# A change to a kernel

A Trainium2 kernel in raw Bass. Each change is traced through the code before it is run; then its result is given, and at the end why.

## The inputs

From the reference program:

~~~python
kernel_name = 'mk_adaln_d1_jaxref_r4_b2df3d'
~~~

The reference program's inputs, by name, type and shape:

~~~text
L0_attn_x: float32 [2, 2048, 256]
L0_attn_Wq: float32 [256, 256]
L0_attn_bq: float32 [256]
L0_attn_Aq: float32 [8, 256]
L0_attn_Bq: float32 [256, 8]
L0_attn_Wk: float32 [256, 256]
L0_attn_bk: float32 [256]
L0_attn_Ak: float32 [8, 256]
L0_attn_Bk: float32 [256, 8]
L0_attn_Wv: float32 [256, 256]
L0_attn_bv: float32 [256]
L0_attn_Av: float32 [8, 256]
L0_attn_Bv: float32 [256, 8]
L0_attn_Wo: float32 [256, 256]
L0_attn_bo: float32 [256]
L0_attn_Ao: float32 [8, 256]
L0_attn_Bo: float32 [256, 8]
L0_ffn_gate_w: float32 [8, 256]
L0_ffn_shared_gate: float32 [512, 256]
L0_ffn_shared_up: float32 [512, 256]
L0_ffn_shared_down: float32 [256, 512]
L0_ffn_r_gate: float32 [8, 512, 256]
L0_ffn_r_up: float32 [8, 512, 256]
L0_ffn_r_down: float32 [8, 256, 512]
L0_c: float32 [2, 256]
L0_wmod: float32 [256, 1536]
~~~

## The kernel

This version passes the check below. Parts that the changes do not touch are left out, as marked.

~~~python
from contextlib import ExitStack
import numpy as np
import concourse.bass as bass
from concourse import mybir
F32 = mybir.dt.float32
BF16 = mybir.dt.bfloat16
U32 = mybir.dt.uint32
ALU = mybir.AluOpType
ACT = mybir.ActivationFunctionType
AX = mybir.AxisListType
P = 128
B, S, D = 2, 2048, 256
H, DH = 16, 16
R = 8
LORA_SCALE = 2.0
F, E = 512, 8
T = B * S
HALF = D // P
FC = F // P
CH = 512
NCH = T // CH
CPB = S // CH
TPC = CH // P
NT = T // P
KT = S // P
NH = B * H
ROWS = 6 * DH
NTILE = NT + E - 1
NSLOT = NTILE * P
ZERO = 3
EPS = 1e-5
AHEAD = 2
Q_RUNS = ((0, 0, 3), (3, 0, 2), (5, 0, 1))
K_RUNS = ((0, 0, 3), (3, 1, 2), (5, 2, 1))
# ... lines 35 to 45 stand in the diff
        eng.wait_ge(semaphore, n)
class Region:
    def __init__(self, nc, start, end):
        self.nc, self.at, self.end = nc, start, end
    def __call__(self, name, shape, dt=F32):
        size = int(np.prod(shape[1:])) * (2 if dt == BF16 else 4)
        t = self.nc.alloc_sbuf_tensor_at(name, shape, dt, offset=self.at)
        self.at += -(-size // 32) * 32
        assert self.at <= self.end, name
        return t
class Steps:
    def __init__(self, eng, sem):
        self.eng, self.sem, self.count, self.loop = eng, sem, 0, None
    def __call__(self, ins):
        ins.then_inc(self.sem, 1)
        self.count += 1
        self.eng.wait_ge(self.sem, self.count if self.loop is None else self.loop + self.count)
    def turns(self, index, per):
        self.loop, self.first = index * per, self.count
    def close(self, trips, per):
        assert self.count == self.first + per, (self.count, self.first, per)
        self.count, self.loop = self.first + trips * per, None
def buffers(name, shape, dt, region, n=2):
    return [region(f"{name}{i}", shape, dt) for i in range(n)]
def block_kernel(nc, io, out):
    with ExitStack() as ctx:
        names = {}
        def sem(name):
            names[name] = ctx.enter_context(nc.semaphore(name))
            return names[name]
        ps = ctx.enter_context(nc.psum_tensor("ps", [P, 8, 512], F32))
        def scratch(name, shape, dt=F32):
            return nc.dram_tensor(name, shape, dt, kind="Internal").ap()
        qk_dram = scratch("qk_parts", (2, 3, B * D, S), BF16)
        o_dram = scratch("head_out", (NH, P, CH))
# ... lines 81 to 95 stand in the diff
        rowmod = held("rowmod", [P, B, 4, D])
        gbo = held("gbo", [P, B, D])
        wgT = held("wgT", [P, HALF, F])
        wuT = held("wuT", [P, HALF, F])
        wdT = held("wdT", [P, FC, D])
# ... lines 101 to 107 stand in the diff
        v_all = r("v_all", [P, NT, D])
        order = ((NH - 2) % NB, (NH - 3) % NB, (NH - 1) % NB)
        vs = {n: r(f"vs{n}", [P, KT, 32]) for n in order[:2]}
# ... lines 111 to 143 left out
        rest = buffers("rest", [P, CH], F32, Region(nc, prob_at, experts_at), UQ)
        r = Region(nc, experts_at, top)
# ... lines 146 to 152 stand in the diff
        for u in range(2):
            o_in.append(r(f"o_in{u}", [P, HALF, CH]))
            l_in.append(r(f"l_in{u}", [P, HALF, CH]))
            x_in.append(r(f"x_in{u}", [P, TPC, D]))
        x1 = buffers("x1", [P, TPC, D], F32, r)
        h2 = buffers("h2", [P, TPC, D], F32, r)
        h2Tc = buffers("h2Tc", [P, HALF, CH], F32, r)
# ... lines 160 to 173 stand in the diff
        tcmp = r("tcmp", [P, 40, E])
        tile_f = r("tile_f", [P, 40])
        tile_e = r("tile_e", [P, 40], U32)
        sc_x = buffers("sc_x", [P, XW], F32, r, NSC)
        sc_ix = buffers("sc_ix", [P, 1], U32, r, NSC)
        route_end = r.at
        sgate = buffers("sgate", [P, CH], F32, r)
# ... lines 181 to 198 stand in the diff
        s_eps = sem("s_eps")
        s_const = sem("s_const")
# ... lines 201 to 223 left out
        s_ones = sem("s_ones")
# ... lines 225 to 235 left out
        s_zero = sem("s_zero")
# ... lines 237 to 249 left out
        s_h2st = [sem(f"s_h2st{u}") for u in range(2)]
        s_h2_free = sem("s_h2_free")
# ... lines 252 to 257 stand in the diff
        s_sig = sem("s_sig")
        s_scx = [sem(f"s_scx{u}") for u in range(NSC)]
        s_scat = [sem(f"s_scat{u}") for u in range(NSC)]
# ... lines 261 to 263 left out
        s_gu_free = sem("s_gu_free")
        s_y = sem("s_y")
# ... lines 266 to 293 stand in the diff
        rows = lambda dram, t, n: dram[bass.ds(t * P, n * P), :].rearrange("(t p) d -> p t d", p=P)
        def root(act, g):
            act.wait_ge(s_var, g + 1)
            act.activation(std[:], mv[:, :, 1], ACT.Sqrt, bias=eps[:, 0:1]).then_inc(s_std, 1)
        def normalize(dve, step, g, u, nth):
            dve.wait_ge(s_x[u], 16 * (nth + 1))
# ... lines 300 to 308 left out
            wait(dve, s_xn_free, g - 1)
# ... lines 310 to 313 left out
        def setup_sync(sp):
            for u in range(2):
                sp.dma_start(x_t[u][:], rows(io["x"], u * TPC, TPC)).then_inc(s_x[u], 16)
            for dst, src in sync_loads:
                sp.dma_start(dst[:], src).then_inc(s_const, 16)
            for dst, name in ((wgT, "wgT"), (wuT, "wuT"), (wdT, "wdT")):
                sp.dma_start(dst[:], io[name]).then_inc(s_shared, 16)
# ... lines 321 to 328 left out
        def setup_tensor(pe):
            pe.wait_ge(s_const, CONST)
            for m in range(4):
                for k in range(HALF):
                    mm = pe.matmul(ps[:, m, k * D:(k + 1) * D], loA[:, m, k * P:(k + 1) * P], loB[:, m, :],
                                   start=True, stop=True)
            mm.then_inc(s_lora, 1)
            pe.wait_ge(s_csilu, 1)
            for v in range(2 * HALF):
                for k in range(HALF):
                    mm = pe.matmul(ps[:, 4, v * B:(v + 1) * B], wmod[:, k, v * P:(v + 1) * P], cS[:, k, :],
                                   start=(k == 0), stop=(k == 1))
            mm.then_inc(s_mcol, 1)
            pe.wait_ge(s_crow, 1)
            pe.wait_ge(s_weff, 1)
            for b in range(B):
                for c in range(2):
                    for k in range(HALF):
                        mm = pe.matmul(ps[:, 2 * b + c, :], cB[:, k, b, :],
                                       wmod[:, k, (c + 1) * 512:(c + 2) * 512], start=(k == 0), stop=(k == 1))
            mm.then_inc(s_mrow, 1)
# ... lines 350 to 356 stand in the diff
            dve.wait_ge(s_csilu, 1)
            dve.tensor_copy(cB[:], cS[:].unsqueeze(3).to_broadcast([P, HALF, B, P])).then_inc(s_crow, 1)
            dve.tensor_scalar(bqk[:, 0:2], bqk_in[:, 0:2], 0.25, None, ALU.mult)
# ... lines 360 to 372 left out
        def gates_vector(dve, step):
# ... lines 374 to 382 left out
            dve.tensor_tensor(gbo[:], rowmod[:, :, 0, :], bo_row[:].unsqueeze(1).to_broadcast([P, B, D]), ALU.mult).then_inc(s_gates, 1)
        def project_sync(sp):
            def load(g, u):
                sp.dma_start(x_t[u][:], rows(io["x"], g * TPC, TPC)).then_inc(s_x[u], 16)
            def store(g, b, j):
                for o in range(UQ):
                    half = o % 2
                    sp.wait_ge(s_qf_free, UQ + UQ * g + o + 1)
                    dst = qk_dram[o // 2].rearrange("s (b c) t -> c s b t", b=B)
                    sp.dma_start(dst[half * P:(half + 1) * P, :, bass.ds(b, 1), bass.ds(j * CH, CH)].squeeze(2),
                                 parts[o][:]).then_inc(s_parts[o], 16)
# ... lines 394 to 400 left out
        def project_tensor(pe):
            pe.sem_inc(s_v, 1)
            def turn(g, u):
                pe.wait_ge(s_norm, g + 1)
                pe.wait_ge(s_hT, g)
                for k in range(HALF):
                    for t in range(TPC):
                        mm = pe.transpose(ps[:, k, t * P:(t + 1) * P], xn[u][:, t, k * P:(k + 1) * P], ident[:])
                mm.then_inc(s_xn_free, 1)
            def proj(g, u):
                pe.wait_ge(s_hT, g + 1)
                for o in range(4):
                    pe.wait_ge(s_qbank_free, UQ * g + o + 1)
                    for k in range(HALF):
                        mm = pe.matmul(ps[:, 2 + o % 2, :], wqkv[:, o // 2, k, (o % 2) * P:(o % 2 + 1) * P],
                                       hT[u][:, k, :], start=(k == 0), stop=(k == 1))
                    mm.then_inc(s_unit, 1)
                for t in range(TPC):
                    pe.wait_ge(s_vbank_free, TPC * g + t + 1)
                    for k in range(HALF):
                        mm = pe.matmul(ps[:, 4 + t % 2, 0:D], hT[u][:, k, t * P:(t + 1) * P], wqkv[:, 2, k, :],
# ... lines 422 to 432 left out
        def project_scalar(act):
# ... lines 434 to 443 left out
            def take(g):
                for o in range(UQ):
                    bank, scale = 2 + o % 2, 0.25 if o < 2 else 1.0
                    act.wait_ge(s_unit, UQ * g + o + 1)
                    act.wait_ge(s_qf_free, UQ * g + o + 1)
                    act.activation(qf[o][:], ps[:, bank, :], ACT.Identity, bias=bqk[:, o:o + 1], scale=scale)
                    act.wait_ge(s_parts[o], 16 * (g + 1))
                    act.activation(parts[o][:, 0, :], ps[:, bank, :], ACT.Identity, bias=bqk[:, o:o + 1],
                                   scale=scale).then_inc(s_qbank_free, 1)
# ... lines 453 to 491 left out
        nth = lambda h: h[0] + h[1] // NB
# ... lines 493 to 531 left out
            def turn(h, last):
                if last >= 2:
                    sp.wait_ge(s_score, 2 * KT * num(h))
                    stack(plus(h, 2))
                head_store(plus(h, -1))
                if last >= 1:
                    maxima(plus(h, 1), last == 1)
                if last == 1:
                    fetch_sums(sp, 0)
                    store_inverse(sp, 0)
# ... lines 542 to 559 left out
        def attend_tensor(pe):
# ... lines 561 to 599 left out
            def turn(h, after):
                for kt in range(1, KT + 1 if after else KT):
                    s = (h, kt) if kt < KT else (plus(h, 1), 0)
                    first, who = LEAD + CPB * (kt - 1), plus(h, 1)
                    turns = first == UNITS and after >= 1
# ... lines 605 to 635 left out
        def attend_vector(dve, step):
# ... lines 637 to 640 left out
            def head(h, last=False):
# ... lines 642 to 650 left out
                dve.wait_ge(s_mrows[buf(h)], 32 * (nth(h) + 1))
# ... lines 652 to 655 left out
            dve.sem_inc(s_ring, 1)
            for p in range(NB):
                dve.sem_inc(s_mrows[p], 32)
# ... lines 659 to 667 left out
        def attend_scalar(act):
            act.sem_inc(s_exp_free, AHEAD)
            act.sem_inc(s_hstore, 16)
# ... lines 671 to 677 left out
            def head_copy(n):
                act.wait_ge(s_prob_free, AHEAD + KT * (n + 1))
# ... lines 680 to 689 left out
        def attend_gpsimd(pool, step):
            pool.wait_ge(s_rest, UQ * NCH)
            for p in range(NB):
# ... lines 693 to 699 stand in the diff
                pool.tensor_copy(vs[buf(h)][:, :, 0:DH],
                                 v_all[:, bass.ds(n // H * KT, KT), bass.ds(n % H * DH, DH)]).then_inc(s_vs, 1)
# ... lines 702 to 704 left out
                pool.wait_ge(s_parts[o], 16 * (NCH + 1))
            padded = xs_dram.rearrange("(n p) d -> p n d", p=P)
# ... lines 707 to 712 stand in the diff
                    stage((i, NB + u))
                    dst, name = ((rgT, "rgT"), (ruT, "ruT"), (rdT, "rdT"))[u]
                    pool.dma_start(dst[:, bass.ds(i, 1)], io[name][:, bass.ds(i, 1)]).then_inc(s_expert, 16)
                zero(i)
            for n in range(NB * (E + 1), NH):
                pool.wait_ge(s_prob_free, AHEAD + KT * (n - NB + 1))
                stage((0, n))
                zero(n - NB * (E + 1) + E)
        def merge_load(sp, g, u, b, j):
# ... lines 722 to 728 left out
            sp.dma_start(x_in[u][:], rows(io["x"], g * TPC, TPC)).then_inc(s_oin[u], 16)
        def merge_sync(sp):
            load = lambda *chunk: merge_load(sp, *chunk)
            def store(g, u):
                sp.wait_ge(s_x1, g + 1)
                sp.dma_start(rows(x1_dram, g * TPC, TPC), x1[u][:]).then_inc(s_x1st[u], 16)
                sp.wait_ge(s_h2, g + 1)
                sp.dma_start(rows(h2_dram, g * TPC, TPC), h2[u][:]).then_inc(s_h2st[u], 16)
# ... lines 737 to 742 stand in the diff
            store(0, 0)
            sp.wait_ge(s_x1, 2)
            load(3, 1, 0, 3)
            store(1, 1)
# ... lines 747 to 754 left out
        OUT_BANK = (0, 5)
        def merge_tensor(pe):
            pe.wait_ge(s_exp_free, AHEAD + 2 * KT * NH)
            pe.wait_ge(s_ring, MAXIMA * NH + 1)
            def out_proj(g, u):
                pe.wait_ge(s_on, g + 1)
                wait(pe, s_x1, g - 1)
                for t in range(TPC):
                    for k in range(HALF):
                        mm = pe.matmul(ps[:, OUT_BANK[u] + t // 2, t % 2 * D:(t % 2 + 1) * D], o_in[u][:, k, t * P:(t + 1) * P],
                                       woT[:, k, :], start=(k == 0), stop=(k == 1))
                mm.then_inc(s_op, 1)
            def turn(g, u):
                pe.wait_ge(s_h2, g + 1)
                pe.wait_ge(s_h2T, g + 1)
                for k in range(HALF):
                    for t in range(TPC):
                        mm = pe.transpose(ps[:, 2 + k, t * P:(t + 1) * P], h2[u][:, t, k * P:(k + 1) * P], ident[:])
                mm.then_inc(s_h2_free, 1)
            def route_logits(g, u):
                pe.wait_ge(s_h2T, g + 2)
                pe.wait_ge(s_lg, g + 1)
                for t in range(TPC):
                    for k in range(HALF):
                        mm = pe.matmul(ps[:, 4, t * E:(t + 1) * E], h2Tc[u][:, k, t * P:(t + 1) * P],
                                       gateT[:, k, :], start=(k == 0), stop=(k == 1))
                mm.then_inc(s_lgp, 1)
# ... lines 782 to 791 left out
        def merge_vector(dve, step):
            def divide(g, u, nth):
                dve.wait_ge(s_oin[u], 80 * (nth + 1))
                dve.tensor_tensor(o_in[u][:], o_in[u][:], l_in[u][:], ALU.mult).then_inc(s_on, 1)
            def residual(g, u, nth, b):
                dve.wait_ge(s_op, g + 1)
                dve.wait_ge(s_x1st[u], 16 * (nth + 1))
                step(dve.tensor_tensor(x1[u][:], ps[:, OUT_BANK[u]:OUT_BANK[u] + 2, :].rearrange(
                                           "p c (t d) -> p (c t) d", d=D),
                                       rowmod[:, bass.ds(b, 1), 0, :].to_broadcast([P, TPC, D]), ALU.mult))
                dve.wait_ge(s_xb, g + 1)
                dve.tensor_tensor(x1[u][:], x1[u][:], x_in[u][:], ALU.add).then_inc(s_x1, 1)
                dve.wait_ge(s_x1, g + 1)
                for t in range(TPC):
                    st = dve.bn_stats(stats2[:, t, :], x1[u][:, t, :])
                step(st)
                hold(dve)
                for t in range(TPC):
                    a = dve.bn_aggr(mv2[:, t, :], stats2[:, t, :])
                a.then_inc(s_var2, 1)
# ... lines 812 to 864 left out
        def merge_scalar(act):
# ... lines 866 to 870 left out
            def take(g, u):
                act.wait_ge(s_h2_free, g + 1)
                for k in range(HALF):
                    act.copy(h2T[:, k, bass.ds(g * CH, CH)], ps[:, 2 + k, :])
                    a = act.copy(h2Tc[u][:, k, :], ps[:, 2 + k, :])
                a.then_inc(s_h2T, 1)
            def take_logits(g):
                act.wait_ge(s_lgp, g + 1)
                act.copy(logits[:, bass.ds(TPC * g, TPC), :].rearrange("p t e -> p (t e)"),
                         ps[:, 4, 0:TPC * E]).then_inc(s_lg, 1)
# ... lines 881 to 891 left out
        def route_vector(dve, step):
# ... lines 893 to 927 left out
            step(dve.tensor_tensor(rt[:], rt[:], onehot[:], ALU.mult))
            step(dve.tensor_reduce(rix[:], rt[:], AX.X, ALU.add))
            dve.tensor_copy(slot[:], rix[:])
            step(dve.tensor_tensor(tcmp[:], count40.unsqueeze(2).to_broadcast([P, 40, E]),
                                   p.unsqueeze(1).to_broadcast([P, 40, E]), ALU.is_ge))
# ... lines 933 to 945 stand in the diff
                sp.wait_ge(s_h2st[u], 16 * (NCH // 2 + 1))
                sp.wait_ge(s_x1st[u], 16 * (NCH // 2 + 1))
            def load(g, u):
                sp.dma_start(xr[u][:], rows(x1_dram, g * TPC, TPC)).then_inc(s_xr[u], 16)
            def token_rows(i, u):
                wait(sp, s_scat[u], 16 * i)
                sp.dma_start(sc_x[u][:, 0:D], h2_dram[bass.ds((NSC * i + u) * P, P), :]).then_inc(s_scx[u], 16)
# ... lines 953 to 956 left out
            def store(g, u):
                sp.wait_ge(s_x2, g + 2)
                sp.dma_start(rows(x2_dram, g * TPC, TPC), xr[u][:]).then_inc(s_x2st[u], 16)
            with sp.Fori(0, NCH // 2 - 1) as i:
                for u in range(2):
                    for v in range(NSC):
                        token_rows(2 * i + u + 1, v)
                    store(2 * i + u, u)
                    sp.wait_ge(s_x2st[u], 16 * (i + 1))
# ... lines 966 to 982 stand in the diff
            with pool.Fori(0, NT // NSC) as i:
                step.turns(i, NSC)
                for u in range(NSC):
                    scatter(i, u)
            step.close(NT // NSC, NSC)
        def shared_tensor(pe):
            pe.wait_ge(s_shared, 48)
            pe.sem_inc(s_gu_free, AHEAD)
            pe.wait_ge(s_lg, NCH + 1)
            def gate_up(g):
                for fc in range(FC):
                    pe.wait_ge(s_gu_free, FC * g + fc + 1)
                    for w, bank in ((wgT, 2 + 2 * (fc % 2)), (wuT, 3 + 2 * (fc % 2))):
                        for k in range(HALF):
                            mm = pe.matmul(ps[:, bank, :], w[:, k, fc * P:(fc + 1) * P],
                                           h2T[:, k, bass.ds(g * CH, CH)], start=(k == 0), stop=(k == 1))
                    mm.then_inc(s_gu, 1)
            def down(g, u):
                pe.wait_ge(s_gu_free, AHEAD + FC * (g + 1))
                pe.wait_ge(s_x2, g + 1)
                for t in range(TPC):
                    for fc in range(FC):
                        mm = pe.matmul(ps[:, 6 + t // 2, t % 2 * D:(t % 2 + 1) * D], hid[u][:, fc, t * P:(t + 1) * P],
                                       wdT[:, fc, :], start=(fc == 0), stop=(fc == FC - 1))
                mm.then_inc(s_y, 1)
# ... lines 1008 to 1023 left out
        def shared_vector(dve, step):
            def hidden(g, u):
                for fc in range(FC):
                    dve.wait_ge(s_silu, FC * g + fc + 1)
                    if fc == 0:
                        wait(dve, s_y, g - 1)
                    dve.tensor_tensor(hid[u][:, fc, :], sgate[fc % 2][:], ps[:, 3 + 2 * (fc % 2), :],
                                      ALU.mult).then_inc(s_gu_free, 1)
            def residual(g, u, nth, b):
                dve.wait_ge(s_y, g + 1)
                step(dve.tensor_tensor(ymod[:], ps[:, 6:8, :].rearrange("p c (t d) -> p (c t) d", d=D),
                                       rowmod[:, bass.ds(b, 1), 3, :].to_broadcast([P, TPC, D]), ALU.mult))
                dve.wait_ge(s_xr[u], 16 * (nth + 1))
                dve.tensor_tensor(xr[u][:], xr[u][:], ymod[:], ALU.add).then_inc(s_x2, 1)
                dve.wait_ge(s_x2, g + 2)
            dve.sem_inc(s_x2, 1)
            hidden(0, 0)
            hidden(1, 1)
            with dve.Fori(0, NCH // 2 - 1) as i:
                step.turns(i, 2)
                for u in range(2):
                    residual(2 * i + u, u, i, i // 2)
# ... lines 1046 to 1240 stand in the diff
            project_sync(sp)
            attend_sync(sp)
# ... lines 1243 to 1249 stand in the diff
            project_tensor(pe)
            attend_tensor(pe)
# ... lines 1252 to 1265 left out
        def _(dve):
            step = Steps(dve, s_chain["dve"])
            setup_vector(dve, step)
            project_vector(dve, step)
            gates_vector(dve, step)
# ... lines 1271 to 1279 stand in the diff
            project_gpsimd(pool)
# ... lines 1281 to 1287 stand in the diff
    def experts(w):
        return w.transpose(2, 0, 1).reshape(-1, P, E, w.shape[1]).transpose(1, 2, 0, 3)
# ... lines 1290 to 1295 stand in the diff
        "wmod": a["L0_wmod"].reshape(HALF, P, 6 * D).transpose(1, 0, 2),
        "loA": np.stack([at("A" + n) for n in names], 1),
        "loB": np.stack([at("B" + n).T for n in names], 1),
        "wT": np.stack([by_rows(at("W" + n)) for n in names], 1),
# ... lines 1300 to 1306 left out
        "rgT": experts(ffn("r_gate")),
        "ruT": experts(ffn("r_up")),
# ... lines 1309 to 1314 stand in the diff
    import concourse.bacc as bacc
    from concourse.bass_utils import run_bass_kernel_spmd
    nc = bacc.Bacc("TRN2", target_bir_lowering=False, num_devices=1)
    arrays, io = {}, {}
    for name, a in laid_out({k: np.asarray(v) for k, v in inputs.items()}).items():
# ... lines 1320 to 1326 stand in the diff
~~~

## The check

Each version is built for the chip and then run in the instruction-level simulator with its race detector on. The run must end, and the outputs must be finite and agree with the reference within bounds. A version can fail by a data race, a semaphore race, a deadlock, NaN or inf, wrong values, a read of memory that it has not written, or a refusal by the build. The simulator fills memory that was never written with NaN and refuses most reads of bytes that still belong to an earlier tile.

## Change 1, to the kernel above

~~~diff
--- before.py
+++ after.py
@@ -35,11 +35,12 @@
 UNITS = KT * CPB
 LEAD = 4 * CPB
 UQ = 2 * D // P
-XW = D + 1
+TAGS = 4
+XW = D + TAGS
 MAXIMA = UNITS + 1
 RING = 3
 NSC = 4
-NG = 8
+NX = 4
 NB = 3
 def wait(eng, semaphore, n):
     if not isinstance(n, int) or n > 0:
@@ -81,15 +82,13 @@
         rl_dram = scratch("inverse_sums", (NH * CPB, CH))
         h2_dram = scratch("h2_rows", (T, D))
         x1_dram = scratch("x1_rows", (T, D))
-        x2_dram = scratch("x2_rows", (T, D))
+        x2_dram = scratch("x2_rows", (T + P, D))
         xs_dram = scratch("sorted_in", (NSLOT, XW))
-        ys_dram = scratch("sorted_out", (NSLOT, D))
         top = nc.sbuf_usable_end // 32 * 32
         expert_bytes = E * 4 * (2 * HALF * F + FC * D)
         experts_at = top - expert_bytes
         held = Region(nc, -(-nc.sbuf_base // 32) * 32, experts_at)
         ident = held("ident", [P, P])
-        before = held("before", [P, P])
         eps = held("eps", [P, 1])
         woT = held("woT", [P, HALF, D])
         gateT = held("gateT", [P, HALF, E])
@@ -101,7 +100,7 @@
         ones = held("ones", [P, P])
         zero_row = held("zero_row", [P, XW])
         sums = held("sums", [P, CH])
-        logits = held("logits", [P, NT, E])
+        tags = held("tags", [P, NT + 1, TAGS])
         iotas = held("iotas", [P, E + NT + 40])
         stage_at = held.at
         r = Region(nc, stage_at, experts_at)
@@ -146,7 +145,11 @@
         rgT = r("rgT", [P, E, HALF, F])
         ruT = r("ruT", [P, E, HALF, F])
         rdT = r("rdT", [P, E, FC, D])
-        r = Region(nc, stage_at, experts_at)
+        late_at = experts_at - 4 * (P + NT * E)
+        r = Region(nc, late_at, experts_at)
+        before = r("before", [P, P])
+        logits = r("logits", [P, NT, E])
+        r = Region(nc, stage_at, late_at)
         h2T = r("h2T", [P, HALF, T])
         after_h2T = r.at
         o_in, l_in, x_in = [], [], []
@@ -160,14 +163,13 @@
         stats2 = r("stats2", [P, TPC, 6])
         mv2 = r("mv2", [P, TPC, 2])
         std2 = r("std2", [P, TPC])
-        r = Region(nc, after_h2T, experts_at)
+        r = Region(nc, after_h2T, late_at)
         onehot = r("onehot", [P, NT, E])
         ra = r("ra", [P, NT, E])
         rb = r("rb", [P, NT, E])
         rt = r("rt", [P, NT, E])
         rmax = r("rmax", [P, NT])
         rix = r("rix", [P, NT])
-        score = r("score", [P, NT])
         slot = r("slot", [P, NT], U32)
         cmp8 = r("cmp8", [P, E, NT])
         segs = r("segs", [P, 4, E])
@@ -181,18 +183,17 @@
         hid = buffers("hid", [P, FC, CH], F32, r)
         ymod = r("ymod", [P, TPC, D])
         xr = buffers("xr", [P, TPC, D], F32, r)
+        xs = buffers("xs", [P, XW], F32, r, NX)
         r = Region(nc, stage_at, experts_at)
-        xs = buffers("xs", [P, XW], F32, r)
         xsT = buffers("xsT", [P, HALF, P], F32, r)
         esig = buffers("esig", [P, F], F32, r)
         ehid = buffers("ehid", [P, F], F32, r)
         ehT = buffers("ehT", [P, FC, P], F32, r)
-        eout = buffers("eout", [P, D], F32, r)
-        cx = buffers("cx", [P, D], F32, r, NG)
-        cix = buffers("cix", [P, 1], U32, r, NG)
+        eout = buffers("eout", [P, D], F32, r, NX)
+        x2_in = buffers("x2_in", [P, D], F32, r, NX)
+        cix = buffers("cix", [P, 1], U32, r, NX)
+        gsel = buffers("gsel", [P, D], F32, r)
         assert r.at <= after_h2T
-        r = Region(nc, experts_at, top)
-        cy = buffers("cy", [P, D], F32, r, NG)
         block = ctx.enter_context(nc.Block())
         s_chain = {e: sem(f"chain_{e}") for e in ("dve", "act", "pool")}
         s_hold = sem("s_hold")
@@ -252,6 +253,7 @@
         s_h2T = sem("s_h2T")
         s_lgp = sem("s_lgp")
         s_lg = sem("s_lg")
+        s_before = sem("s_before")
         s_oh = sem("s_oh")
         s_rank = sem("s_rank")
         s_route = sem("s_route")
@@ -266,28 +268,28 @@
         s_x2 = sem("s_x2")
         s_x2st = [sem(f"s_x2st{u}") for u in range(2)]
         s_xsc = sem("s_xsc")
-        s_xs = [sem(f"s_xs{u}") for u in range(2)]
+        s_xs = [sem(f"s_xs{u}") for u in range(NX)]
         s_xs_free = sem("s_xs_free")
         s_xsT = sem("s_xsT")
-        s_egu = sem("s_egu")
+        s_egate = sem("s_egate")
+        s_eup = sem("s_eup")
         s_esig = sem("s_esig")
         s_ehid = sem("s_ehid")
         s_ehTp = sem("s_ehTp")
         s_ehT = sem("s_ehT")
         s_ey = sem("s_ey")
         s_eout = sem("s_eout")
-        s_est = [sem(f"s_est{u}") for u in range(2)]
-        s_cx = [sem(f"s_cx{u}") for u in range(NG)]
-        s_cy = [sem(f"s_cy{u}") for u in range(NG)]
+        s_sel = sem("s_sel")
         s_ix = sem("s_ix")
+        s_x2in = [sem(f"s_x2in{u}") for u in range(NX)]
         s_out = sem("s_out")
-        s_ost = [sem(f"s_ost{u}") for u in range(NG)]
+        s_ost = [sem(f"s_ost{u}") for u in range(NX)]
         def hold(eng):
             eng.sem_inc(s_hold, 1)
         sync_loads = [
             (loA, io["loA"]), (loB, io["loB"]), (ident, io["ident"]), (bqk_in, io["bqk"]),
             (bv_row, io["bv"].partition_broadcast(P)), (bo_row, io["bo"].partition_broadcast(P)),
-            (gateT, io["gateT"]), (before, io["before"]), (iotas, io["iotas"]),
+            (gateT, io["gateT"]), (tags, io["tags"]), (iotas, io["iotas"]),
         ]
         scalar_loads = [(cT, io["cT"]), (wT, io["wT"]), (wmod, io["wmod"])]
         CONST = 16 * len(sync_loads + scalar_loads)
@@ -350,7 +352,7 @@
         def setup_vector(dve, step):
             step(dve.memset(eps[:], EPS))
             dve.memset(ones[:], 1.0)
-            step(dve.memset(zero_row[:], 0.0))
+            step(dve.memset(zero_row[:, 0:D], 0.0))
             dve.sem_inc(s_eps, 1)
             normalize(dve, step, 0, 0, 0)
             normalize(dve, step, 1, 1, 0)
@@ -693,7 +695,8 @@
                 step(pool.memset(ks[p][ROWS:ROWS + 2, :], 1.0))
                 step(pool.memset(vs[p][:], 0.0))
                 step(pool.memset(vs[p][:, :, DH:DH + 1], 1.0))
-            pool.sem_inc(s_ones, 1)
+            pool.tensor_copy(zero_row[:, D:XW], tags[:, NT, :]).then_inc(s_ones, 1)
+            pool.wait_ge(s_ones, 1)
             pool.wait_ge(s_vbank_free, AHEAD + NT)
             def stage(h):
                 n = num(h)
@@ -707,6 +710,7 @@
             def zero(piece):
                 pool.dma_start(padded[:, bass.ds(piece * ZERO, ZERO), :],
                                zero_row[:].unsqueeze(1).to_broadcast([P, ZERO, XW])).then_inc(s_zero, 16)
+            pool.dma_start(x2_dram[T:T + P, :], zero_row[:, 0:D]).then_inc(s_zero, 16)
             with pool.Fori(0, E) as i:
                 for u in range(NB):
                     pool.wait_ge(s_prob_free, AHEAD + KT * (NB * i + u + 1))
@@ -737,6 +741,7 @@
             sp.wait_ge(s_head, NH)
             load(1, 1, 0, 1)
             fetch_sums(sp, 1)
+            sp.dma_start(before[:], io["before"]).then_inc(s_before, 16)
             sp.wait_ge(s_x1, 1)
             load(2, 0, 0, 2)
             store_inverse(sp, 1)
@@ -933,13 +938,14 @@
             step(dve.tensor_reduce(tile_f[:], tcmp[:], AX.X, ALU.add))
             dve.tensor_scalar(tile_e[:], tile_f[:], float(E - 1), None, ALU.min).then_inc(s_route, 1)
         def route_tensor(pe):
+            pe.wait_ge(s_before, 16)
             pe.wait_ge(s_oh, 1)
             pe.matmul(ps[:, 0, 0:NT * E], before[:], onehot[:].rearrange("p t e -> p (t e)"), start=True, stop=True)
             pe.matmul(ps[:, 1, 0:NT * E], ones[:], onehot[:].rearrange("p t e -> p (t e)"),
                       start=True, stop=True).then_inc(s_rank, 1)
         def route_scalar(act):
             act.wait_ge(s_oh, 1)
-            act.activation(score[:], rmax[:], ACT.Sigmoid).then_inc(s_sig, 1)
+            act.activation(tags[:, 0:NT, 0], rmax[:], ACT.Sigmoid).then_inc(s_sig, 1)
         def shared_sync(sp):
             sp.wait_ge(s_route, 1)
             for u in range(2):
@@ -966,17 +972,21 @@
                     load(2 * i + u + 2, u)
             for v in range(NSC):
                 token_rows(NCH - 1, v)
-            for u in range(2):
-                store(NCH - 2 + u, u)
+            store(NCH - 2, 0)
+            for u in range(NSC):
+                sp.wait_ge(s_scat[u], 16 * (NT // NSC))
+            for n in range(NX):
+                routed_load(sp, (0, n))
+            store(NCH - 1, 1)
         def scatter_gpsimd(pool, step):
             pool.wait_ge(s_route, 1)
             pool.wait_ge(s_sig, 1)
-            pool.wait_ge(s_zero, 16 * NTILE // ZERO)
+            pool.wait_ge(s_zero, 16 * (NTILE // ZERO + 1))
             def scatter(i, u):
                 pool.wait_ge(s_scx[u], 16 * (i + 1))
                 hold(pool)
                 pool.tensor_copy(sc_ix[u][:], slot[:, bass.ds(NSC * i + u, 1)])
-                step(pool.tensor_copy(sc_x[u][:, D:XW], score[:, bass.ds(NSC * i + u, 1)]))
+                step(pool.tensor_copy(sc_x[u][:, D:XW], tags[:, bass.ds(NSC * i + u, 1), :].squeeze(1)))
                 hold(pool)
                 pool.indirect_dma_start(xs_dram, bass.IndirectOffsetOnAxis(sc_ix[u][:, 0:1], 0), sc_x[u][:],
                                         None).then_inc(s_scat[u], 16)
@@ -1046,195 +1056,184 @@
                     hidden(2 * i + u + 2, u)
             step.close(NCH // 2 - 1, 2)
             residual(NCH - 2, 0, NCH // 2 - 1, B - 1)
-            residual(NCH - 1, 1, NCH // 2 - 1, B - 1)
-        LAST = NTILE - 3
+            return lambda: residual(NCH - 1, 1, NCH // 2 - 1, B - 1)
+        tnum = lambda k: NX * k[0] + k[1]
+        tnth = lambda k: k[0] + k[1] // NX
+        tbuf = lambda k: k[1] % NX
+        pair = lambda k: k[1] % 2
+        def turns(eng, turn, lead, step=None):
+            trips = (NTILE - 3) // NX
+            for n in range(-lead, NX):
+                turn((0, n))
+            with eng.Fori(0, trips - 1) as i:
+                if step:
+                    step.turns(i, NX)
+                for u in range(NX):
+                    turn((i + 1, u))
+            if step:
+                step.close(trips - 1, NX)
+            for n in range(NX * trips, NTILE):
+                turn((0, n))
+        def later(k, n):
+            t = (k[0], k[1] + n)
+            return t if not isinstance(k[0], int) or 0 <= tnum(t) < NTILE else None
+        def routed_load(sp, k):
+            u = tbuf(k)
+            wait(sp, s_xs_free, tnum(k) - NX + 1)
+            wait(sp, s_sel, tnum(k) - NX + 1)
+            sp.dma_start(xs[u][:], xs_dram[bass.ds(tnum(k) * P, P), :]).then_inc(s_xs[u], 16)
         def routed_sync(sp):
-            for u in range(NSC):
-                sp.wait_ge(s_scat[u], 16 * (NT // NSC))
-            sp.wait_ge(s_y, NCH)
-            def load(k, u):
-                sp.wait_ge(s_xs_free, k + 1)
-                sp.dma_start(xs[u][:], xs_dram[bass.ds(k * P, P), :]).then_inc(s_xs[u], 16)
-            def store(k, u):
-                sp.wait_ge(s_eout, k + 2)
-                sp.dma_start(ys_dram[bass.ds(k * P, P), :], eout[u][:]).then_inc(s_est[u], 16)
-            load(0, 0)
-            load(1, 1)
-            load(2, 0)
-            with sp.Fori(0, LAST // 2) as i:
-                for u in range(2):
-                    load(2 * i + u + 3, 1 - u)
-                    store(2 * i + u, u)
-            for k in range(LAST, NTILE):
-                store(k, k % 2)
+            with sp.Fori(1, NTILE // NX) as i:
+                for u in range(NX):
+                    routed_load(sp, (i, u))
+            for n in range(NTILE // NX * NX, NTILE):
+                routed_load(sp, (0, n))
+            for u in range(NX):
+                sp.wait_ge(s_ost[u], 16 * ((NTILE - u + NX - 1) // NX))
         def routed_tensor(pe):
-            pe.sem_inc(s_xs_free, AHEAD)
-            pe.wait_ge(s_x2, NCH + 1)
             pe.wait_ge(s_expert, 48 * E)
-            def turn_in(k, u):
-                pe.wait_ge(s_xsc, k + 1)
-                pe.wait_ge(s_xsT, k)
+            def turn_in(k):
+                pe.wait_ge(s_xsc, tnum(k) + 1)
+                wait(pe, s_xsT, tnum(k))
                 for c in range(HALF):
-                    mm = pe.transpose(ps[:, 0, c * P:(c + 1) * P], xs[u][:, c * P:(c + 1) * P], ident[:])
+                    mm = pe.transpose(ps[:, 0, c * P:(c + 1) * P], xs[tbuf(k)][:, c * P:(c + 1) * P], ident[:])
                 mm.then_inc(s_xs_free, 1)
-            def gate_up(k, u):
-                e = pe.value_load(tile_e[0:1, bass.ds(k, 1)], min_val=0, max_val=E - 1)
-                pe.wait_ge(s_xsT, k + 1)
-                wait(pe, s_ehid, k)
-                for w, bank in ((rgT, 1 + 2 * u), (ruT, 2 + 2 * u)):
-                    for c in range(HALF):
-                        mm = pe.matmul(ps[:, bank, :], xsT[u][:, c, :], w[:, bass.ds(e, 1), c, :].squeeze(1),
-                                       start=(c == 0), stop=(c == 1))
-                mm.then_inc(s_egu, 1)
-                return e
-            def turn_hidden(k, u):
-                pe.wait_ge(s_ehid, k + 2)
-                pe.wait_ge(s_ehT, k + 1)
+            def gate_or_up(k, e, w, bank, done):
+                u = pair(k)
+                for c in range(HALF):
+                    mm = pe.matmul(ps[:, bank + 2 * u, :], xsT[u][:, c, :], w[:, bass.ds(e, 1), c, :].squeeze(1),
+                                   start=(c == 0), stop=(c == 1))
+                mm.then_inc(done, 1)
+            def turn_hidden(k):
+                u = pair(k)
+                pe.wait_ge(s_ehid, tnum(k) + 1)
+                wait(pe, s_ehT, tnum(k))
                 for c in range(FC):
                     mm = pe.transpose(ps[:, 5, c * P:(c + 1) * P], ehid[u][:, c * P:(c + 1) * P], ident[:])
                 mm.then_inc(s_ehTp, 1)
-            def down(k, u):
-                e = pe.value_load(tile_e[0:1, bass.ds(k, 1)], min_val=0, max_val=E - 1)
-                pe.wait_ge(s_ehT, k + 2)
-                pe.wait_ge(s_eout, k + 1)
+            def down(k):
+                u = pair(k)
+                e = expert_of(k)
+                if isinstance(k[0], int) and tnum(k) == 0:
+                    pe.wait_ge(s_x2, NCH + 1)
+                pe.wait_ge(s_ehT, tnum(k) + 1)
+                wait(pe, s_eout, tnum(k) - 1)
                 for c in range(FC):
-                    mm = pe.matmul(ps[:, 6, 0:D], ehT[u][:, c, :], rdT[:, bass.ds(e, 1), c, :].squeeze(1),
+                    mm = pe.matmul(ps[:, 6 + u, 0:D], ehT[u][:, c, :], rdT[:, bass.ds(e, 1), c, :].squeeze(1),
                                    start=(c == 0), stop=(c == FC - 1))
                 mm.then_inc(s_ey, 1)
-            turn_in(0, 0)
-            gate_up(0, 0)
-            turn_in(1, 1)
-            with pe.Fori(0, LAST // 2) as i:
-                for u in range(2):
-                    gate_up(2 * i + u + 1, 1 - u)
-                    turn_hidden(2 * i + u, u)
-                    turn_in(2 * i + u + 2, u)
-                    down(2 * i + u, u)
-            for k in range(LAST, NTILE):
-                if k + 1 < NTILE:
-                    gate_up(k + 1, (k + 1) % 2)
-                turn_hidden(k, k % 2)
-                if k + 2 < NTILE:
-                    turn_in(k + 2, k % 2)
-                down(k, k % 2)
+            def expert_of(k):
+                return pe.value_load(tile_e[0:1, bass.ds(tnum(k), 1)], min_val=0, max_val=E - 1)
+            def turn(k):
+                this, next1, next2 = (later(k, n) for n in range(3))
+                if next1:
+                    e = expert_of(next1)
+                    pe.wait_ge(s_xsT, tnum(next1) + 1)
+                    wait(pe, s_esig, tnum(next1) - 1)
+                    gate_or_up(next1, e, rgT, 1, s_egate)
+                if this:
+                    turn_hidden(this)
+                if next1:
+                    wait(pe, s_ehid, tnum(next1) - 1)
+                    gate_or_up(next1, e, ruT, 2, s_eup)
+                if next2:
+                    turn_in(next2)
+                if this:
+                    down(this)
+            turns(pe, turn, 2)
         def routed_scalar(act):
-            def silu(k, u):
-                act.wait_ge(s_egu, k + 1)
-                wait(act, s_ehid, k)
+            def silu(k):
+                u = pair(k)
+                act.wait_ge(s_egate, tnum(k) + 1)
+                wait(act, s_ehid, tnum(k) - 1)
                 act.activation(esig[u][:], ps[:, 1 + 2 * u, :], ACT.Silu).then_inc(s_esig, 1)
-            def take(k, u):
-                act.wait_ge(s_ehTp, k + 1)
-                wait(act, s_ey, k - 1)
+            def take(k):
+                u = pair(k)
+                act.wait_ge(s_ehTp, tnum(k) + 1)
+                wait(act, s_ey, tnum(k) - 1)
                 act.copy(ehT[u][:].rearrange("p c n -> p (c n)"), ps[:, 5, :]).then_inc(s_ehT, 1)
-            act.sem_inc(s_ehT, 1)
-            silu(0, 0)
-            silu(1, 1)
-            take(0, 0)
-            silu(2, 0)
-            take(1, 1)
-            with act.Fori(1, LAST // 2) as i:
-                for u in range(2):
-                    silu(2 * i + u + 1, 1 - u)
-                    take(2 * i + u, u)
-            for k in range(LAST, NTILE):
-                if k + 1 < NTILE:
-                    silu(k + 1, (k + 1) % 2)
-                take(k, k % 2)
-        def routed_vector(dve):
-            dve.wait_ge(s_x2, NCH + 1)
-            dve.sem_inc(s_ehid, 1)
-            dve.sem_inc(s_eout, 1)
-            def weigh_rows(k, u, nth):
-                dve.wait_ge(s_xs[u], 16 * (nth + 1))
-                dve.tensor_scalar(xs[u][:, 0:D], xs[u][:, 0:D], xs[u][:, D:XW], None, ALU.mult).then_inc(s_xsc, 1)
-            def rows_in(k, u):
-                dve.wait_ge(s_xs_free, AHEAD + k + 1)
-                wait(dve, s_egu, k - 1)
-                dve.tensor_copy(xsT[u][:].rearrange("p c n -> p (c n)"), ps[:, 0, 0:D]).then_inc(s_xsT, 1)
-            def hidden(k, u):
-                dve.wait_ge(s_esig, k + 1)
-                wait(dve, s_ehTp, k - 1)
+            def turn(k):
+                if later(k, 1):
+                    silu(later(k, 1))
+                if later(k, 0):
+                    take(k)
+            turns(act, turn, 1)
+        def routed_vector(dve, step, last_residual):
+            def weigh_rows(k):
+                u = tbuf(k)
+                dve.wait_ge(s_xs[u], 16 * (tnth(k) + 1))
+                dve.tensor_scalar(xs[u][:, 0:D], xs[u][:, 0:D], xs[u][:, D:D + 1], None,
+                                  ALU.mult).then_inc(s_xsc, 1)
+            def rows_in(k):
+                dve.wait_ge(s_xs_free, tnum(k) + 1)
+                wait(dve, s_eup, tnum(k) - 1)
+                dve.tensor_copy(xsT[pair(k)][:].rearrange("p c n -> p (c n)"), ps[:, 0, 0:D]).then_inc(s_xsT, 1)
+            def hidden(k):
+                u = pair(k)
+                dve.wait_ge(s_esig, tnum(k) + 1)
+                dve.wait_ge(s_eup, tnum(k) + 1)
+                wait(dve, s_ehTp, tnum(k) - 1)
                 dve.tensor_tensor(ehid[u][:], esig[u][:], ps[:, 2 + 2 * u, :], ALU.mult).then_inc(s_ehid, 1)
-            def take(k, u, nth):
-                dve.wait_ge(s_ey, k + 1)
-                dve.wait_ge(s_est[u], 16 * nth)
-                dve.tensor_copy(eout[u][:], ps[:, 6, 0:D]).then_inc(s_eout, 1)
-            weigh_rows(0, 0, 0)
-            weigh_rows(1, 1, 0)
-            rows_in(0, 0)
-            rows_in(1, 1)
-            weigh_rows(2, 0, 1)
-            hidden(0, 0)
-            hidden(1, 1)
-            rows_in(2, 0)
-            weigh_rows(3, 1, 1)
-            take(0, 0, 0)
-            hidden(2, 0)
-            rows_in(3, 1)
-            weigh_rows(4, 0, 2)
-            take(1, 1, 0)
-            with dve.Fori(1, LAST // 2) as i:
-                for u in range(2):
-                    hidden(2 * i + u + 1, 1 - u)
-                    rows_in(2 * i + u + 2, u)
-                    weigh_rows(2 * i + u + 3, 1 - u, i + 1 + u)
-                    take(2 * i + u, u, i)
-            for k in range(LAST, NTILE):
-                if k + 1 < NTILE:
-                    hidden(k + 1, (k + 1) % 2)
-                if k + 2 < NTILE:
-                    rows_in(k + 2, k % 2)
-                take(k, k % 2, k // 2)
-        def combine_sync(sp):
+            def select(k):
+                u, flag = pair(k), xs[tbuf(k)][:, D + 2:D + 4]
+                wait(dve, s_eout, tnum(k) - 1)
+                step(dve.tensor_scalar(gsel[u][:], rowmod[:, 0, 3, :], flag[:, 0:1], None, ALU.mult))
+                dve.scalar_tensor_tensor(gsel[u][:], rowmod[:, 1, 3, :], flag[:, 1:2], gsel[u][:], ALU.mult,
+                                         ALU.add).then_inc(s_sel, 1)
+            def index(k):
+                u = tbuf(k)
+                wait(dve, s_ost[u], 16 * tnth(k))
+                dve.tensor_copy(cix[u][:], xs[u][:, D + 1:D + 2]).then_inc(s_ix, 1)
+            def take(k):
+                dve.wait_ge(s_ey, tnum(k) + 1)
+                dve.wait_ge(s_sel, tnum(k) + 1)
+                dve.wait_ge(s_ix, tnum(k) + 1)
+                dve.tensor_tensor(eout[tbuf(k)][:], ps[:, 6 + pair(k), 0:D], gsel[pair(k)][:],
+                                  ALU.mult).then_inc(s_eout, 1)
+            def finish(k):
+                u = tbuf(k)
+                dve.wait_ge(s_eout, tnum(k) + 1)
+                dve.wait_ge(s_x2in[u], 16 * (tnth(k) + 1))
+                dve.tensor_tensor(eout[u][:], eout[u][:], x2_in[u][:], ALU.add).then_inc(s_out, 1)
+            def turn(k):
+                this, next1, next2, next3 = (later(k, n) for n in range(4))
+                if next1:
+                    hidden(next1)
+                if next2:
+                    rows_in(next2)
+                if next3:
+                    weigh_rows(next3)
+                if next1:
+                    index(next1)
+                    select(next1)
+                if this:
+                    take(this)
+                    finish(this)
+                if isinstance(k[0], int) and tnum(k) == -2:
+                    last_residual()
+            turns(dve, turn, 3, step)
+        def routed_gpsimd(pool):
             for u in range(2):
-                sp.wait_ge(s_x2st[u], 16 * NCH // 2)
-            def load(i, u):
-                sp.dma_start(cx[u][:], x2_dram[bass.ds((NG * i + u) * P, P), :]).then_inc(s_cx[u], 16)
-            def store(i, u):
-                sp.wait_ge(s_out, NG * i + u + 1)
-                sp.dma_start(out[bass.ds((NG * i + u) * P, P), :], cx[u][:]).then_inc(s_ost[u], 16)
-            for u in range(NG):
-                load(0, u)
-            with sp.Fori(1, NT // NG) as i:
-                for u in range(NG):
-                    store(i - 1, u)
-                for u in range(NG):
-                    sp.wait_ge(s_ost[u], 16 * i)
-                    load(i, u)
-            for u in range(NG):
-                store(NT // NG - 1, u)
-            for u in range(NG):
-                sp.wait_ge(s_ost[u], 16 * (NT // NG))
-                sp.wait_ge(s_est[u % 2], 16 * ((NTILE + 1 - u % 2) // 2))
-        def combine_gpsimd(pool):
-            for u in range(2):
-                pool.wait_ge(s_est[u], 16 * ((NTILE + 1 - u) // 2))
-            with pool.Fori(0, NT // NG) as i:
-                for u in range(NG):
-                    pool.wait_ge(s_ix, NG * i + u + 1)
-                    hold(pool)
-                    pool.indirect_dma_start(cy[u][:], None, ys_dram,
-                                            bass.IndirectOffsetOnAxis(cix[u][:, 0:1], 0)).then_inc(s_cy[u], 16)
-        def combine_vector(dve, step):
-            def index(t, u):
-                dve.tensor_copy(cix[u][:], slot[:, bass.ds(t, 1)]).then_inc(s_ix, 1)
-            def tile(i, u):
-                dve.wait_ge(s_cy[u], 16 * (i + 1))
-                step(dve.tensor_tensor(cy[u][:], cy[u][:], rowmod[:, bass.ds(i // (NT // NG // B), 1), 3, :]
-                                       .squeeze(1), ALU.mult))
-                dve.wait_ge(s_cx[u], 16 * (i + 1))
-                dve.tensor_tensor(cx[u][:], cx[u][:], cy[u][:], ALU.add).then_inc(s_out, 1)
-                dve.wait_ge(s_out, NG * i + u + 1)
-            for u in range(NG):
-                index(u, u)
-            with dve.Fori(0, NT // NG - 1) as i:
-                step.turns(i, NG)
-                for u in range(NG):
-                    tile(i, u)
-                    index(NG * (i + 1) + u, u)
-            step.close(NT // NG - 1, NG)
-            for u in range(NG):
-                tile(NT // NG - 1, u)
+                pool.wait_ge(s_x2st[u], 16 * NCH // 2)
+            def gather(k):
+                u = tbuf(k)
+                pool.wait_ge(s_ix, tnum(k) + 1)
+                wait(pool, s_out, tnum(k) - NX + 1)
+                hold(pool)
+                pool.indirect_dma_start(x2_in[u][:], None, x2_dram, bass.IndirectOffsetOnAxis(cix[u][:, 0:1], 0)
+                                        ).then_inc(s_x2in[u], 16)
+            def scatter(k):
+                u = tbuf(k)
+                pool.wait_ge(s_out, tnum(k) + 1)
+                hold(pool)
+                pool.indirect_dma_start(out, bass.IndirectOffsetOnAxis(cix[u][:, 0:1], 0), eout[u][:], None
+                                        ).then_inc(s_ost[u], 16)
+            def turn(k):
+                if later(k, 1):
+                    gather(later(k, 1))
+                if later(k, 0):
+                    scatter(k)
+            turns(pool, turn, 1)
         @block.sync
         def _(sp):
             setup_sync(sp)
@@ -1243,7 +1242,6 @@
             merge_sync(sp)
             shared_sync(sp)
             routed_sync(sp)
-            combine_sync(sp)
         @block.tensor
         def _(pe):
             setup_tensor(pe)
@@ -1271,9 +1269,8 @@
             attend_vector(dve, step)
             merge_vector(dve, step)
             route_vector(dve, step)
-            shared_vector(dve, step)
-            routed_vector(dve)
-            combine_vector(dve, step)
+            last_residual = shared_vector(dve, step)
+            routed_vector(dve, step, last_residual)
         @block.gpsimd
         def _(pool):
             step = Steps(pool, s_chain["pool"])
@@ -1281,7 +1278,7 @@
             attend_gpsimd(pool, step)
             merge_gpsimd(pool, step)
             scatter_gpsimd(pool, step)
-            combine_gpsimd(pool)
+            routed_gpsimd(pool)
 def laid_out(a):
     def by_rows(w):
         return w.T.reshape(-1, P, w.shape[0]).transpose(1, 0, 2)
@@ -1290,6 +1287,7 @@
     names = ("q", "k", "v", "o")
     at = lambda n: a["L0_attn_" + n]
     ffn = lambda n: a["L0_ffn_" + n]
+    token = (np.arange(P)[:, None] + P * np.arange(NT + 1))[:, :, None]
     return {
         "x": at("x").reshape(T, D),
         "cT": a["L0_c"].T.reshape(HALF, P, B).transpose(1, 0, 2),
@@ -1309,6 +1307,7 @@
         "rdT": experts(ffn("r_down")),
         "ident": np.eye(P, dtype=np.float32),
         "before": np.triu(np.ones((P, P), np.float32), 1),
+        "tags": np.concatenate([token * 0, token, token < S, (token >= S) & (token < T)], 2).astype(np.float32),
         "iotas": np.tile(np.concatenate([np.arange(E) - E, P * np.arange(NT), np.arange(40)]), (P, 1)).astype(np.float32),
     }
 def kernel(**inputs):
@@ -1320,7 +1319,7 @@
         a = np.ascontiguousarray(a)
         arrays["in_" + name] = a
         io[name] = nc.dram_tensor("in_" + name, a.shape, mybir.dt.from_np(a.dtype), kind="ExternalInput").ap()
-    out = nc.dram_tensor("out", (T, D), F32, kind="ExternalOutput").ap()
+    out = nc.dram_tensor("out", (T + P, D), F32, kind="ExternalOutput").ap()
     block_kernel(nc, io, out)
     got = run_bass_kernel_spmd(nc, [arrays], core_ids=[0]).results[0]["out"]
-    return got.reshape(B, S, D)
+    return got[:T].reshape(B, S, D)
~~~

### Trace

1. The hunks in order.
- Constants: `TAGS = 4`, so `XW = 260`; `NX = 4` replaces `NG`.
- DRAM: `x2_dram` gains P rows; `ys_dram` goes.
- SBUF: `before` and `logits` leave the held region for `late_at`. `tags` [P,33,4] is held. `score`, `cx` and `cy` go. `xs` becomes four buffers placed after `xr`. `eout` and `x2_in` are four each, and `gsel` is a pair.
- - Semaphores: `s_before`, `s_egate`, `s_eup`, `s_sel` and `s_x2in` come in; `s_ost` goes from eight to four; `s_egu`, `s_est`, `s_cx` and `s_cy` go.
- Setup: the memset covers `zero_row[:, 0:D]`, and Pool fills the rest. A DMA zeroes the extra rows of `x2_dram`.
- Merge and route: a late DMA of `before`, and a sigmoid into `tags[:, 0:NT, 0]`.
- Shared and scatter: routed loads 0..3 start early, and the last residual is deferred.
- Routed: all five engine programs are rewritten, with `out` scattered by token. `out` has T+P rows.

2. Space. Held: 512+32+2048+64+8192+2048+3·4096+512+1056+2048+544+320 = 29664. The old total was 30656, so `stage_at` falls by 992 while the late area takes 1536. If the usable end is 212992 with base near 0, `experts_at` is 114688 and stage-to-late is 83488. Merge: 32768+24576+24576+96+32+32 = 82080. Shared through `xs`: 32768+4096+384+1024+128+1280+320+4224+128+4096+16384+4096+8192+4224 = 81344. Both fit. The exact base is not printed; merge loses 544 bytes of slack. The routed area is 2048+3·4096+4096+4096+128+2048 = 24704, below 32768, so its assertion holds.

3. Does `tags` hold the right bytes? The host builds [P,33,4]: 0, token, token<S, the second batch flag. Column NT gives token 4096+p and both flags 0. `zero_row[:, D:XW]` copies it, and `pool.wait_ge(s_ones, 1)` precedes the DMAs that read it. The `s_rest` wait stands before this; its producers are left out. The zeroing count is 13 pieces plus one, matched by `16 * (NTILE // ZERO + 1)` = 224. The sigmoid writes columns 0..31 only, disjoint from column 32, and Pool waits for `s_sig` before scattering.

4. `before` overwrites the tail of the attention area. Its DMA follows `sp.wait_ge(s_head, NH)`, and PE reads it after `s_before` reaches 16. Which attention buffer lies there is left out. `logits` is written only after `s_lgp`.

5. Trips. NTILE = 39, `trips` = 9. The prologue runs -lead..3, the loop i = 0..7 runs tiles 4..35, and the tail 36..38. `later` in the loop reaches at most 35+3 = 38. DVE performs one `step` per turn, four per trip, so `close(8, 4)` agrees. Sync loads 0..3 early, 4..35 in its loop and 36..38 after. Final `s_ost` counts are 10, 10, 10, 9, the tiles per residue.

6. Could the deferred residual deadlock? DVE turn -3 needs xs load 0, and turn -2 needs `turn_in(0)` and load 1. Sync issues loads 0..3 before `store(7, 1)`, which waits for `s_x2` 9. PE reaches `turn_in(0)` after shared down(7), which needs `s_x2` 8, given by residual(6). After `rows_in(0)` and `weigh_rows(1)` DVE runs residual(7), giving 9. That releases both `down(0)` and the store. No cycle.

7. Aliases with `h2T`: `xsT` is first written after `turn_in(0)` increments `s_xs_free`. The Trainium skill's TensorE page says MATMULs complete in program order, so every shared read of `h2T` has ended. `esig`, `ehid`, `cix` and `gsel` follow. `xs` overlaps `h2Tc`, whose readers ended before routing.

8. PSUM. Gate tile k uses bank 1+2u behind `s_esig >= k-1`; up uses 2+2u behind `s_ehid >= k-1`. Bank 0 waits `s_xsT >= k`, bank 5 waits `s_ehT >= k`, bank 6+u waits `s_eout >= k-1`. Tile 20: silu(18), hidden(18), rows_in(19), take(19) on ACT and take(18) on DVE are the freeing reads. Shared banks 2..5 were released through `s_gu_free`, and 6..7 through `s_x2` 9.

9. SBUF reuse at tile 20. `xs[0]` waits for turn_in(16) and select(16); index(16) precedes select(16) on DVE. `xsT[0]` waits `s_eup >= 19`, that is up(18). `ehid[0]` waits `s_ehTp >= 19`, `ehT[0]` waits `s_ey >= 19`. `gsel[0]` waits `s_eout >= 19`. `cix[0]` waits `s_ost[0] >= 80`, the five scatters of tiles 0..16. `eout[0]` is covered by the same wait through `s_ix`. `x2_in[0]` waits `s_out >= 17`, finish(16).

10. Steady-state cycle? PE turn k supplies gate(k+1), then needs hidden(k), done in DVE turn k-1. DVE index(k+1) waits for scatter(k-3); Pool does gather(k-2) before it, whose index came in DVE turn k-3. Pool gather(k+1) precedes scatter(k) and needs index(k+1) and, through `s_out`, finish(k-3). Tail: at k=38 only take and finish remain, and Pool skips the gather. It drains.

11. Values. A token's row carries its own index and flags, `gsel` picks its batch's modulation row, and x2 is fetched by the same index. Stores complete before the gather through `s_x2st` 64 each. Padding rows give 0·gate + 0. Index 4223 is exact in float.

12. Is every scatter to `out` disjoint from the others in flight? Real tokens appear once. Within one tile, padding rows go to T+p, distinct by partition. Across tiles, however, two tiles with padding at p both name row T+p. scatter(37) and scatter(38) have different `s_ost` semaphores, and nothing waits between them. The DMA page of the Trainium skill says two such DMAs are unordered. Both write zero, and `got[:T]` discards these rows. Logically this is a write-write overlap; whether it is reported depends on how indirect destinations are tracked. The printed lines do not settle that: several `xs_dram` scatters were already in flight, but to disjoint rows.

13. Weighing: waits, counts, aliases and values close. The only open item is the repeated dump row of step 12, harmless in value and dependent on the detector's treatment of indirect writes. The riskiest closed access is `rows_in(0)` writing over `h2T`, held by `dve.wait_ge(s_xs_free, tnum(k) + 1)`. The forecast leans to a pass, with a data race on the dump rows as the main alternative.

Verdict before the run: it passes the check (chance of passing: 66 in 100).

### Result

The version failed with a data race.

~~~text
RaceCondition: Single-core race (core 0)
WRITE(out) without proper synchronization with prior op WRITE(out) that updates s_ost1 to 160, but this WRITE only waited on s_ost1 >= 144. Both are SDMA packets (numbered per (queue, engine) ring, over the whole run, in the order their producers registered them): prior is packet #146 on SWDGE queue 0 (qPoolDynamic) engine 0; current is packet #147 on SWDGE queue 0 (qPoolDynamic) engine 0: same ring (engine 0), but no packet from #146 up to (not including) #147 carries DMB or WB, and a bit on the later packet itself orders nothing before it. Remedy: DMB or WB on the earlier packet (or one betw [cut]
Prior Instruction I-7886 :  PL DMACopy out=[dt.float32@out_set:[[256, 4224], [1, 256]]] in=[dt.float32@eout1_176_set:[[256, 128], [1, 256]], dt.uint32@cix1_184_set:[[1, 128], [1, 1]], R[Pool_last_index_7884]] queue=qPoolDynamic mode=Copy oob_is_err=True cce_op=AluOpType.bypass single_packet=False ant_dge_precooked=False  update:S[s_ost1]+=16
Current Instruction I-7891 :  PL DMACopy out=[dt.float32@out_set:[[256, 4224], [1, 256]]] in=[dt.float32@eout2_177_set:[[256, 128], [1, 256]], dt.uint32@cix2_185_set:[[1, 128], [1, 1]], R[Pool_last_index_7889]] queue=qPoolDynamic mode=Copy oob_is_err=True cce_op=AluOpType.bypass single_packet=False ant_dge_precooked=False  update:S[s_ost2]+=16
~~~

## Trying a fix

Step 12 names this fault. `s_ost1` reaches 160 at the tenth scatter from `eout[1]`, tile 37; the current `eout[2]` scatter is tile 38, and the covered 144 is tile 33. The message is cut in its remedy. Pool must wait for the preceding scatter's full count.

~~~diff
--- before.py
+++ after.py
@@ -1226,4 +1226,7 @@
                 u = tbuf(k)
                 pool.wait_ge(s_out, tnum(k) + 1)
+                prior = later(k, -1)
+                if prior:
+                    pool.wait_ge(s_ost[tbuf(prior)], 16 * (tnth(prior) + 1))
                 hold(pool)
                 pool.indirect_dma_start(out, bass.IndirectOffsetOnAxis(cix[u][:, 0:1], 0), eout[u][:], None
~~~

Each scatter now follows the completed write of the tile before it, and so of all earlier ones. At tile 38 the count is 16 * 10 on `s_ost[1]`; at a loop trip's first tile, `tbuf` gives 3 and `tnth` gives the earlier trip. The awaited DMA is already issued, so no cycle arises, and no memory is added. The reported pair is the last two scatters, so little remains behind it except the value comparison. Chance of passing: 90 in 100.

The patched version passed the check.

The run confirms that waiting on `s_ost` for the preceding tile removes the reported race and that the outputs agree; the patched version was not run on a chip. The patch cures the fault but orders more than needed: scatters of tiles with disjoint rows also lose their overlap, and `gather(k + 2)` stands behind each wait. Dump rows of their own for each tile would be another place to mend.

## Why change 1 failed

The rule that decides the case is that two DMAs writing the same bytes need a completion wait between them. It comes from the Trainium skill's DMA page, and the message applies it even to two packets on one ring: a write after an earlier write is not ordered there. The message prints `out` as a whole and names no row. That the shared bytes are dump rows follows from the code, in which each real token is scattered once and every padding row at p carries the index T+p.

Before the change, Sync stored `out` by token tile, each DMA to its own rows, and padding rows went only into `ys_dram`, at each tile's own place.

A chip would not be harmed in its result by this pair: padding rows carry zero inputs and zero flags and gather a zeroed x2 row, so both writes are zero, and `got[:T]` drops those rows. Not run on a chip.

The trace in hindsight. The failing place is step 12, and it was reached. The step left the case open because it did not know how the detector tracks indirect destinations, and noted that the data are zero and discarded. Neither of these last two facts bears on the check, under which a version "fails by a data race" whatever the values.

The same step offered the `xs_dram` scatters in flight as a comparison and noted that their rows are disjoint. Those scatters passing is what tracking by actual rows would give, and such tracking would catch a repeated dump row. Indirect writes that are not tracked at all would have let them pass too, so the comparison excluded only tracking by whole tensor and could not support a pass.

Step 13 then called the overlap "harmless in value" and ranked it below a pass.

To carry over. When padding rows of several tiles are scattered by index to a shared dump area, check that a completion wait orders each scatter before the next that can name the same row; equal values and a discarded result do not satisfy the race check.
